# A change to a kernel

A Trainium2 kernel in raw Bass. Each change is traced through the code before it is run; then its result is given, and at the end why.

## The inputs

From the reference program:

~~~python
kernel_name = 'mk_prb_d1_jaxref_r8_616b84'
~~~

The reference program's inputs, by name, type and shape:

~~~text
L0_attn_x: float32 [4, 512, 128]
L0_attn_w_qkv: float32 [384, 128]
L0_attn_w_proj: float32 [128, 128]
L0_attn_b_proj: float32 [128]
L0_attn_rel_bias_table: float32 [32, 16]
L0_ffn_q_nw: float32 [255, 128]
L0_ffn_q_nb: float32 [255]
L0_ffn_q_w1: float32 [256, 128, 16]
L0_ffn_q_b1: float32 [256, 16]
L0_ffn_q_w2: float32 [256, 16, 128]
L0_ffn_q_b2: float32 [256, 128]
L0_ffn_k_nw: float32 [255, 128]
L0_ffn_k_nb: float32 [255]
L0_ffn_k_w1: float32 [256, 128, 16]
L0_ffn_k_b1: float32 [256, 16]
L0_ffn_k_w2: float32 [256, 16, 128]
L0_ffn_k_b2: float32 [256, 128]
L0_ffn_v_nw: float32 [255, 128]
L0_ffn_v_nb: float32 [255]
L0_ffn_v_w1: float32 [256, 128, 16]
L0_ffn_v_b1: float32 [256, 16]
L0_ffn_v_w2: float32 [256, 16, 128]
L0_ffn_v_b2: float32 [256, 128]
L0_ffn_f_nw: float32 [255, 128]
L0_ffn_f_nb: float32 [255]
L0_ffn_f_w1: float32 [256, 128, 16]
L0_ffn_f_b1: float32 [256, 16]
L0_ffn_f_w2: float32 [256, 16, 128]
L0_ffn_f_b2: float32 [256, 128]
~~~

## The kernel

This version passes the check below. Parts that the changes do not touch are left out, as marked.

~~~python
from contextlib import ExitStack
import concourse.bass as bass
from concourse import mybir
F32 = mybir.dt.float32
F32R = mybir.dt.float32r
BF16 = mybir.dt.bfloat16
I32 = mybir.dt.int32
ALU = mybir.AluOpType
ACT = mybir.ActivationFunctionType
X = mybir.AxisListType.X
P = 128
NB, NS = 4, 512
KT = NS // P
NT = NB * KT
H, D = 16, 8
HG = 4
HR = P // HG
NG = H // HG
BUCKETS = 32
SAT = 96
WIN = P + 2 * SAT
STRIP = 2 * NS - P
LEAVES, LW, NODES = 256, 16, 256
LB = P // LW
BLK = LEAVES // LB
TILES = NT + BLK
GT = 4
GROUPS = TILES // GT
GPS = GROUPS // NG
NTREE = 3
TF = 3
ROW = P + 1
WROW = 2 * P + 1
U = HG * KT
LAG = 4
SLOTS = U + LAG
WEIGH_AT = 5
STAGES = [(1, "x0"), (3, "h0"), (5, "m0"), (6, "x1"), (8, "y0"), (9, "h1"), (11, "m1"), (13, "x2"), (15, "y1"),
          (17, "h2"), (18, "m2"), (19, "y2")]
EPS_LN, EPS_SD = 1e-5, 1e-5
LOWEST = -3.0e38
C_ID, C_LQ, C_LK, C_HEAD, C_ONE, C_LEAF, C_B8, C_T, C_REV, C_N = 0, 128, 129, 130, 134, 138, 139, 171, 219, 347
CREDIT = {"ks": 1, "km": 1, "max": 2, "acc": 1, "osb": 1, "pv": 8, "p2": 17, "ot": 1, "pr": 1, "at": 1, "ex": 2,
          "yl": 1, "hr": 1, "hh": 1, "hm": 1, "mk": 1, "yy": 1, "st": 16,
          "f_xs": 2, "f_h": 2, "f_hr": 2, "f_hm": 2, "f_y": 2, "f_yl": 2, "f_st0": 16, "f_st1": 16}
FG = 4
F_PE = "x0 x1 h0 m0 x2 h1 m1 x3 y0 h2 m2 y1 h3 m3 y2 y3".split()
F_DVE = "x0 x1 x2 m0 x3 m1 y0 m2 y1 m3 y2 y3".split()
def window(kt):
    return max(0, P * kt - SAT), min(NS, P * kt + P + SAT)
def stages(tree, g, at):
    return [] if tree is None else [(what[0], GPS * g + int(what[1])) for slot_, what in STAGES if slot_ == at]
def backward(a):
    (step, n), (one, cols) = a.ap
    return bass.AP(tensor=a.tensor, offset=a.offset + one * (cols - 1), ap=[[step, n], [-one, cols]])
def build(nc, x, wq, wk, wv, wp, bp, table, onehot, cf, cb, nw, nb, wl, b2, out):
    bias_hi = nc.dram_tensor("bias_hi", [H, 2 * NS], F32).ap()
    bias_lo = nc.dram_tensor("bias_lo", [H, 2 * NS], F32).ap()
    bias_bf = nc.dram_tensor("bias_bf", [H, 2 * NS], BF16).ap()
    xs = [nc.dram_tensor(f"xs{t}", [TILES * P, ROW], F32).ap() for t in range(2)]
    ys = [nc.dram_tensor(f"ys{t}", [TILES * P, P], F32).ap() for t in range(NTREE)]
    ctx = ExitStack()
    with ctx:
        def sb(name, shape, dt=F32):
            return ctx.enter_context(nc.sbuf_tensor(name, shape, dt))
        xnT = sb("xnT", [P, NB * NS])
# ... lines 67 to 79 left out
        acc = sb("acc", [P, NT, P])
# ... lines 81 to 89 left out
        xr = sb("xr", [P, NT, ROW])
        yt = sb("yt", [P, NTREE, NT, P])
# ... lines 92 to 96 left out
        yl = sb("yl", [P, GT, P])
        slot = sb("slot", [P, NTREE + 1, NT], I32)
        leaf = sb("leaf", [P, NTREE + 1, NT], I32)
        ew = sb("ew", [P, (NTREE + 1) * TILES], I32)
        st = sb("st", [P, 8, NT])
        whole = sb("whole", [P, NT + BLK], I32)
        sm = sb("sm", [P, 5, TILES])
        flat = lambda a: a.rearrange("p a b -> p (a b)")
        t1, t2, t3 = flat(pt[:, 0]), flat(pt[:, 1]), flat(yt[:, 0])
        xn2T = flat(yt[:, 1])
        end = strip[:].rearrange("p a b -> p (a b)").bitcast(F32)
        tok = lambda a: a.rearrange("p (t c) -> p t c", c=P)
        f_hi = km[0:H, 0, 0:2].rearrange("p a b -> p (a b)")
# ... lines 110 to 113 left out
        b_ex, b_pT = (ks[:], flat(mx[:])), (osb[:], attT[:])
        f_wt = end[:, 0:FG * GT * WROW].rearrange("p (q t c) -> p q t c", q=FG, c=WROW)
        f_xl = end[:, FG * GT * WROW:FG * GT * (WROW + ROW)].rearrange("p (q t c) -> p q t c", q=FG, c=ROW)
        f_xTs, f_hr, f_hm, f_yl = (tuple(pt[:, k // 2, k % 2 * 2 + i].rearrange("p (t c) -> p t c", c=P)
                                         for i in range(2)) for k in range(4))
        ps = ctx.enter_context(nc.psum_tensor("ps", [P, 8, NS], F32))
        OB, WB = 4, 6
        BB = {"x": 5, "h": 5, "m": 7, "y": 7}
        PJ = (1, 0)
        bank = lambda i: ps[:, i, :]
        S = {n: ctx.enter_context(nc.semaphore(n)) for n in (
            "d_x d_c d_w d_u d_b d_f d_z d_n d_sc z_mx "
            "tick rt_in rt_out ones ln_sub ln_sq ln_out xT_ps xT_sb tab_ps tab_sb v_ps v_sb lg bit oh5 rk rt id wsc "
            "proj p1 mt p2 pv ot at pr h ex osb ats vr qs ks km max qs2 rc norm acc "
            "ld0 ld1 st xT xTs hh hr mk hm yy yl "
            "fx0 fx1 fx2 fx3 fw0 fw1 fw2 fw3 f_st0 f_st1 f_x f_xs f_h f_hr f_m f_hm f_y f_yl "
            "g_y g_b g_o0 g_o1 g_o2 g_o3 t_ps t_sb s_ps s_mx s_ex pT_ps pT_sb o_ps y_sb y_add dv d_out").split()}
        LD = [S["ld0"], S["ld1"]]
        FX, FW = ([S[f"{n}{q}"] for q in range(FG)] for n in ("fx", "fw"))
        FST = [S["f_st0"], S["f_st1"]]
        block = ctx.enter_context(nc.Block())
        def f_weights(eng, m, q, tiles):
            for k in tiles:
                e = eng.value_load(ew[0:1, bass.ds(m * GT + (TF * TILES + k), 1)], min_val=0, max_val=4 * BLK - 1)
                eng.dma_start(f_wt[:, q, k, :], wl[bass.ds(e, 1), :, :].rearrange("a p c -> p (a c)")).then_inc(FW[q], 16)
        @block.sync
        def _(sp):
            for n, k in CREDIT.items():
                sp.sem_inc(S[n], k)
            sp.dma_start(acc[:], x.rearrange("b (t p) c -> p (b t) c", p=P)).then_inc(S["d_x"], 16)
            sp.dma_start(cst[:], cf).then_inc(S["d_c"], 16)
            sp.dma_start(cbt[:], cb).then_inc(S["d_c"], 16)
            for i, t in enumerate((xTs, hr)):
                sp.dma_start(flat(t[0:BUCKETS]), onehot[:, i * NS:(i + 1) * NS]).then_inc(S["d_f"], 16)
            sp.dma_start(tab_s, table).then_inc(S["d_f"], 16)
            sp.dma_start(bpb, bass.AP(tensor=bp.tensor, offset=0, ap=[[0, P], [1, P]])).then_inc(S["d_w"], 16)
            for dst, src in ((wv_s, wv), (wp_s, wp), (wq_s, wq), (wk_s, wk)):
                sp.dma_start(dst[:], src).then_inc(S["d_w"], 16)
            for i, bucket in enumerate((BUCKETS // 2 - 1, BUCKETS - 1)):
                sp.dma_start(far[:, i, :], bass.AP(tensor=table.tensor, offset=bucket * H, ap=[[0, P], [1, H]])
                             ).then_inc(S["d_w"], 16)
            sp.wait_ge(S["z_mx"], 1)
            n = 3
            zeros = flat(mx[:])[:, 0:n * ROW].unsqueeze(1).to_broadcast([P, TILES // n, n * ROW])
            for t in range(2):
                sp.dma_start(xs[t].rearrange("(p a r) c -> p a (r c)", p=P, r=n),
                             zeros).then_inc(S["d_z"], 16)
            sp.wait_ge(S["tab_sb"], 3)
            sp.dma_start(bias_hi, f_hi.bitcast(F32)).then_inc(S["d_b"], 16)
            sp.dma_start(bias_lo, f_lo.bitcast(F32)).then_inc(S["d_b"], 16)
            sp.dma_start(bias_bf, f_bf).then_inc(S["d_b"], 16)
            sp.wait_ge(S["d_b"], 48)
            for dst, tab in ((u_hi, bias_hi), (u_lo, bias_lo)):
                sp.dma_start(dst[:].bitcast(F32), bass.AP(tensor=tab.tensor, offset=NS - P - SAT,
                                                          ap=[[1, P], [2 * NS, H], [1, WIN]])).then_inc(S["d_u"], 16)
            sp.dma_start(strip[:], bass.AP(tensor=bias_bf.tensor, offset=0,
                                           ap=[[1, P], [2 * NS, H], [1, STRIP]])).then_inc(S["d_u"], 16)
            sp.wait_ge(S["ln_out"], 2)
            sp.dma_start(t3[:, 0:3 * NODES].rearrange("p (a n) -> p a n", n=NODES), nw[:, 0:3, :]).then_inc(S["d_n"], 16)
            sp.dma_start(t3[:, 3 * NODES:6 * NODES].rearrange("p (a n) -> p a n", n=NODES),
                         bass.AP(tensor=nb.tensor, offset=0, ap=[[0, P], [NODES, 3], [1, NODES]])).then_inc(S["d_n"], 16)
            def load(t, m, par, n):
                for k in range(GT):
                    e = sp.value_load(ew[0:1, bass.ds(n * GT + k, 1)], min_val=0, max_val=4 * BLK - 1)
                    sp.dma_start(wt[:, par, k, :], wl[bass.ds(e, 1), :, :].rearrange("a p c -> p (a c)")).then_inc(LD[par], 16)
                sp.dma_start(xl[:, par], xs[t % 2][bass.ds(m * GT * P, GT * P), :].rearrange("(t p) c -> p t c", p=P)
                             ).then_inc(LD[par], 16)
            def store(t, m, n):
                sp.wait_ge(S["yl"], n + 1 + CREDIT["yl"])
                sp.dma_start(ys[t][bass.ds(m * GT * P, GT * P), :].rearrange("(t p) c -> p t c", p=P), yl[:]
                             ).then_inc(S["st"], 16)
            def tree(t, n0, following):
                with sp.Fori(0, GROUPS // 2 - 1) as i:
                    for par in range(2):
                        m = i * 2 + par
                        store(t, m, m + n0)
                        load(t, m + 2, par, m + (n0 + 2))
                if following is not None:
                    sp.wait_ge(S["d_sc"], 16 * NT * (following + 1))
                for par in range(2):
                    store(t, GROUPS - 2 + par, n0 + GROUPS - 2 + par)
                    if following is not None:
                        load(following, par, par, n0 + GROUPS + par)
            def f_rows(m, q):
                sp.dma_start(f_xl[:, q], xs[TF % 2][bass.ds(m * GT * P, GT * P), :].rearrange("(t p) c -> p t c", p=P)
                             ).then_inc(FX[q], 16)
            sp.wait_ge(S["d_sc"], 16 * NT)
            load(0, 0, 0, 0)
            load(0, 1, 1, 1)
            for t in range(NTREE):
                tree(t, t * GROUPS, t + 1 if t + 1 < NTREE else None)
            sp.wait_ge(S["acc"], NB + CREDIT["acc"])
            sp.dma_start(end[:, 0:NODES], nw[:, TF, :]).then_inc(S["d_n"], 16)
            sp.dma_start(end[:, NODES:2 * NODES], bass.AP(tensor=nb.tensor, offset=TF * NODES, ap=[[0, P], [1, NODES]])
                         ).then_inc(S["d_n"], 16)
            sp.wait_ge(S["id"], TF + 1)
            for q in range(FG):
                f_weights(sp, q, q, range(GT))
            sp.wait_ge(S["d_sc"], 16 * NT * (TF + 1))
            for q in range(FG):
                f_rows(q, q)
            def f_store(m, q):
                sp.wait_ge(S["f_yl"], m + 1 + CREDIT["f_yl"])
                sp.dma_start(ys[0][bass.ds(m * GT * P, GT * P), :].rearrange("(t p) c -> p t c", p=P), f_yl[q % 2]
                             ).then_inc(FST[q % 2], 16)
            with sp.Fori(0, GROUPS // FG - 1) as i:
# ... lines 220 to 226 left out
            for q in range(FG):
                f_store(GROUPS - FG + q, q)
            for b in range(NB):
                sp.wait_ge(S[f"g_o{b}"], 16 * KT)
                sp.dma_start(out[b].rearrange("(t p) c -> p t c", p=P), acc[:, b * KT:(b + 1) * KT, :]).then_inc(S["d_out"], 16)
            sp.wait_ge(S["d_out"], 16 * NB)
        @block.gpsimd
        def _(pool):
            pool.memset(flat(mx[:]), 0.0).then_inc(S["z_mx"], 1)
            pool.memset(xr[:, :, P:ROW], 0.0).then_inc(S["ones"], 1)
            pool.memset(v_aug[:].rearrange("p a b c d -> p (a b c d)"), 1.0).then_inc(S["ones"], 1)
            def scatter(t):
                pool.wait_ge(S["id"], t + 1)
                if t >= 2:
                    pool.wait_ge(S["mk"], GROUPS * (t - 1) + CREDIT["mk"])
                for k in range(NT):
                    pool.indirect_dma_start(out=xs[t % 2][:, :], out_offset=bass.IndirectOffsetOnAxis(ap=slot[:, t, k:k + 1], axis=0),
                                            in_=xr[:, k, :], in_offset=None).then_inc(S["d_sc"], 16)
                pool.wait_ge(S["d_sc"], 16 * NT * (t + 1))
            def fetch(dst, src, idx, op, done):
                pool.indirect_dma_start(out=dst, out_offset=None, in_=src[:, :],
                                        in_offset=bass.IndirectOffsetOnAxis(ap=idx, axis=0), compute_op=op).then_inc(done, 16)
            def gather(t, dst):
                pool.wait_ge(S["st"], 16 * GROUPS * (t + 1) + CREDIT["st"])
                for src, idx, g, op in ((ys[t], slot, "g_y", ALU.bypass), (b2, leaf, "g_b", ALU.add)):
                    for k in range(NT):
                        fetch(dst[:, k, :], src, idx[:, t, k:k + 1], op, S[g])
                    pool.wait_ge(S[g], 16 * NT * (t + 1))
            pool.wait_ge(S["d_z"], 32)
            for t in range(NTREE):
                scatter(t)
            for t in range(NTREE):
                gather(t, yt[:, t])
            scatter(TF)
            pool.wait_ge(S["y_add"], 1)
            for k in range(NT):
                fetch(acc[:, k, :], b2, leaf[:, TF, k:k + 1], ALU.add, S["g_b"])
            pool.wait_ge(S["g_b"], 16 * NT * (TF + 1))
            for q in range(2):
                pool.wait_ge(FST[q], 16 * (GROUPS // 2) + CREDIT["f_st0"])
            for k in range(NT):
                fetch(acc[:, k, :], ys[0], slot[:, TF, k:k + 1], ALU.add, S[f"g_o{k // KT}"])
        @block.vector
        def _(dve):
            V = nc.vector
            count = [0]
            def then(ins):
                count[0] += 1
                ins.then_inc(S["dv"], 1)
                dve.wait_ge(S["dv"], count[0])
            col = lambda c, n=1: cst[:, c:c + n]
            lg_bank = lambda k: bank(k).rearrange("p (t n) -> p t n", n=NODES)
            def norm(src, dst, k, diff, sq):
                then(V.tensor_reduce(st[:, k, :], src, X, ALU.add))
                then(V.tensor_scalar(st[:, k, :], st[:, k, :], -1.0 / P, None, ALU.mult))
                V.tensor_tensor(diff, src, st[:, k, :].unsqueeze(2).to_broadcast([P, NT, P]), ALU.add).then_inc(S["ln_sub"], 1)
                dve.wait_ge(S["ln_sq"], k // 2 + 1)
                then(V.tensor_reduce(st[:, k + 1, :], sq, X, ALU.add))
            def inverse_root(k, nth):
                v, r, e = st[:, k, :], st[:, 6, :], st[:, 7, :]
                dve.wait_ge(S["rt_in"], nth)
                dve.wait_ge(S["rt_out"], nth)
                then(V.reciprocal(r, st[:, 5, :]))
                then(V.tensor_tensor(e, r, r, ALU.mult))
                then(V.tensor_tensor(e, e, v, ALU.mult))
                then(V.tensor_scalar(e, e, -0.5, 1.5, ALU.mult, ALU.add))
                then(V.tensor_tensor(v, r, e, ALU.mult))
            dve.wait_ge(S["d_x"], 16)
            norm(acc[:], None, 0, tok(t1), tok(t2))
            V.tensor_scalar(st[:, 1, :], st[:, 1, :], 1.0 / P, EPS_LN, ALU.mult, ALU.add).then_inc(S["rt_in"], 1)
            inverse_root(1, 1)
            V.tensor_tensor(tok(t1), tok(t1), st[:, 1, :].unsqueeze(2).to_broadcast([P, NT, P]), ALU.mult).then_inc(S["ln_out"], 1)
            dve.wait_ge(S["ln_out"], 1)
            norm(tok(t1), None, 2, tok(t3), tok(t2))
            V.tensor_scalar(st[:, 3, :], st[:, 3, :], 1.0 / (P - 1), None, ALU.mult).then_inc(S["rt_in"], 1)
            dve.wait_ge(S["rt_out"], 2)
            then(V.tensor_scalar(st[:, 6, :], st[:, 5, :], 1e-18, None, ALU.max))
            then(V.reciprocal(st[:, 6, :], st[:, 6, :]))
            then(V.tensor_tensor(st[:, 6, :], st[:, 6, :], st[:, 3, :], ALU.mult))
            then(V.tensor_tensor(st[:, 6, :], st[:, 6, :], st[:, 5, :], ALU.add))
            V.tensor_scalar(st[:, 3, :], st[:, 6, :], 0.5, EPS_SD, ALU.mult, ALU.add).then_inc(S["rt_in"], 1)
            inverse_root(3, 3)
            V.tensor_tensor(xr[:, :, 0:P], tok(t3), st[:, 3, :].unsqueeze(2).to_broadcast([P, NT, P]), ALU.mult).then_inc(S["ln_out"], 1)
            dve.wait_ge(S["tab_ps"], 1)
            rev = ps[0:H, WB - 1:WB + 1, :]
            two = lambda a: a.rearrange("p (a b) -> p a b", a=2)
            V.tensor_copy(two(f_hi), rev).then_inc(S["tab_sb"], 1)
            dve.wait_ge(S["tab_sb"], 1)
            V.tensor_tensor(two(f_lo), rev, two(f_hi).bitcast(F32), ALU.subtract).then_inc(S["tab_sb"], 1)
            V.tensor_copy(two(f_bf), rev).then_inc(S["tab_sb"], 1)
            dve.wait_ge(S["d_w"], 16 * 7)
            dve.wait_ge(S["d_c"], 32)
            V.tensor_copy(rev_r[:], col(C_REV, P)).then_inc(S["wsc"], 1)
            V.tensor_scalar(wq_s[:], wq_s[:], float(D) ** -0.5, None, ALU.mult).then_inc(S["wsc"], 1)
            V.tensor_tensor(acc[:], acc[:], bpb.unsqueeze(1).to_broadcast([P, NT, P]), ALU.add).then_inc(S["wsc"], 1)
            dve.wait_ge(S["ones"], 2)
            def route(t, nbv, bits, work):
                wb = work.bitcast(BF16)
                part = lambda a, n: wb[:, a * NT:(a + n) * NT].rearrange("p (t n) -> p t n", n=n)
                for k in range(8):
                    dve.wait_ge(S["lg"], 8 * t + k + 1)
                    V.tensor_tensor(bits[:, 2 * k:2 * k + 2, :], lg_bank(k), nbv.unsqueeze(1).to_broadcast([P, 2, NODES]),
                                    ALU.is_gt).then_inc(S["bit"], 1)
                dve.wait_ge(S["bit"], 8 * t + 8)
                at, here = 0, None
                for lv in range(5):
                    n = 1 << lv
                    nxt = part(at, 2 * n).rearrange("p t (j two) -> p t j two", two=2)
                    b = bits[:, :, n - 1:2 * n - 1]
                    if lv == 0:
                        V.tensor_scalar(nxt[:, :, :, 0], b, -1.0, 1.0, ALU.mult, ALU.add)
                        then(V.tensor_copy(nxt[:, :, :, 1], b))
                    else:
                        then(V.tensor_tensor(nxt[:, :, :, 1], here, b, ALU.mult))
                        then(V.tensor_tensor(nxt[:, :, :, 0], here, nxt[:, :, :, 1], ALU.subtract))
                    here, at = part(at, 2 * n), at + 2 * n
                dve.sem_inc(S["oh5"], 1)
                low = bits[:, :, 127:255]
                for n, nm in ((64, 2.0), (32, 4.0)):
                    kids = low.rearrange("p t (j two) -> p t j two", two=2)
                    dif, nxt = part(at, n), part(at + n, n)
                    then(V.tensor_tensor(dif, kids[:, :, :, 1], kids[:, :, :, 0], ALU.subtract))
                    then(V.scalar_tensor_tensor(dif, dif, nm, bits[:, :, n - 1:2 * n - 1], ALU.add, ALU.mult))
                    then(V.tensor_tensor(nxt, dif, kids[:, :, :, 0], ALU.add))
                    low, at = nxt, at + 2 * n
                then(V.tensor_tensor(low, low, col(C_B8, BLK).unsqueeze(1).to_broadcast([P, NT, BLK]), ALU.add))
                then(V.tensor_tensor(low, low, here, ALU.mult))
                then(V.tensor_reduce(st[:, 4, :], low, X, ALU.add))
                then(V.tensor_scalar(leaf[:, t, :], st[:, 4, :], float(LEAVES * t), None, ALU.add))
                then(V.tensor_scalar(whole[:, 0:NT], leaf[:, t, :], LB - 1, None, ALU.bitwise_and))
                if t:
                    dve.wait_ge(S["d_sc"], 16 * NT * t)
                V.tensor_copy(xr[:, :, P], whole[:, 0:NT])
                dve.wait_ge(S["rk"], t + 1)
                c = lambda i, n=BLK: sm[:, i, 0:n]
                then(V.tensor_scalar(whole[:, NT:NT + BLK], ps[:, 1, 0:BLK], float(P - 1), None, ALU.add))
                then(V.tensor_scalar(whole[:, NT:NT + BLK], whole[:, NT:NT + BLK], -P, None, ALU.bitwise_and))
                then(V.tensor_copy(c(0), whole[:, NT:NT + BLK]))
                V.memset(c(2), 1.0)
                then(V.memset(c(3), 0.0))
                then(V.tensor_tensor_scan(c(3), c(2), c(0), 0.0, ALU.mult, ALU.add))
                then(V.tensor_tensor(c(1), c(3), c(0), ALU.subtract))
                rows = work[:, 32 * NT:64 * NT].rearrange("p (t n) -> p t n", n=BLK)
                V.tensor_tensor(rows, bank(0).rearrange("p (t n) -> p t n", n=BLK),
                                c(1).unsqueeze(1).to_broadcast([P, NT, BLK]), ALU.add).then_inc(S["rt"], 1)
                dve.wait_ge(S["rt"], t + 1)
                then(V.tensor_tensor(rows, rows, here, ALU.mult))
                then(V.tensor_reduce(st[:, 5, :], rows, X, ALU.add))
                V.tensor_copy(slot[:, t, :], st[:, 5, :])
                past = wb[:, 62 * NT:62 * NT + TILES * BLK].rearrange("p (t n) -> p t n", n=BLK)
                then(V.tensor_tensor(past, c(3).unsqueeze(1).to_broadcast([P, TILES, BLK]),
                                     col(C_T, TILES).unsqueeze(2).to_broadcast([P, TILES, BLK]), ALU.is_le))
                then(V.tensor_reduce(c(4, TILES), past, X, ALU.add))
                then(V.tensor_scalar(ew[:, t * TILES:(t + 1) * TILES], c(4, TILES), float(BLK - 1), float(BLK * t),
                                     ALU.min, ALU.add))
                dve.sem_inc(S["id"], 1)
            bits_a = yt[:, 2].rearrange("p a b -> p (a b)").bitcast(BF16).rearrange("p (t n) -> p t n", n=NODES)
            dve.wait_ge(S["d_n"], 32)
            nbs = t3[:, 3 * NODES:6 * NODES]
            then(V.tensor_scalar(nbs, nbs, -1.0, None, ALU.mult))
            dve.wait_ge(S["xT_sb"], 4)
            for t in range(NTREE):
                route(t, nbs[:, t * NODES:(t + 1) * NODES], bits_a, t1)
            def split_q(n, par):
                dve.wait_ge(S["h"], 2 * n + 2)
                V.scalar_tensor_tensor(qs[:, par], qs[:, par].bitcast(F32), col(C_LQ), bank(PJ[0]), ALU.mult, ALU.add
                                       ).then_inc(S["qs"], 1)
            def split_k(n, par):
                dve.wait_ge(S["h"], 2 * n + 1)
                dve.wait_ge(S["km"], HG * n + 1)
                V.scalar_tensor_tensor(ks[:], ks[:], col(C_LK), bank(PJ[1]), ALU.mult, ALU.add).then_inc(S["ks"], 1)
                dve.wait_ge(S["ks"], n + 1 + CREDIT["ks"])
                for j in range(HG):
                    V.tensor_scalar(km[:, par, j], ks[:], col(C_HEAD + j), col(C_ONE + j), ALU.mult, ALU.add
                                    ).then_inc(S["km"], 1)
            def row_max(n, g, u):
                qt, j = divmod(u, HG)
                dve.wait_ge(S["p1"], U * n + u + 1)
                dve.sem_inc(S["tick"], 1)
                b0 = P * qt
                V.tensor_tensor_reduce(out=bank(u % 2), in0=bank(u % 2), in1=strip[:, HG * g + j, b0:b0 + NS],
                                       scale=1.0, scalar=LOWEST, op0=ALU.add, op1=ALU.max,
                                       accum_out=mx[:, qt, HR * j + 24:HR * j + 25]).then_inc(S["max"], 1)
            def sub_max(n, par):
                dve.wait_ge(S["mt"], n + 1)
                V.tensor_tensor(qs[:, par], qs[:, par].bitcast(F32), bank(WB), ALU.subtract).then_inc(S["qs2"], 1)
            def normalise(n, b, g):
                dve.wait_ge(S["ot"], n + 1 + CREDIT["ot"])
                if g == 0:
                    dve.wait_ge(S["at"], b + CREDIT["at"])
                o = bank(WB).rearrange("p (t j r) -> p t j r", t=KT, r=HR)
                V.reciprocal(rc[:], o[:, :, :, D]).then_inc(S["rc"], 1)
                dve.wait_ge(S["rc"], n + 1)
                a = att[:, :, g * HG * D:(g + 1) * HG * D].rearrange("p t (j d) -> p t j d", d=D)
                V.tensor_tensor(a, o[:, :, :, 0:D], rc[:].unsqueeze(3).to_broadcast([P, KT, HG, D]), ALU.mult
                                ).then_inc(S["norm"], 1)
            def add_out(b):
                dve.wait_ge(S["pr"], b + 1 + CREDIT["pr"])
                a = acc[:, bass.ds(b * KT, KT), :]
                V.tensor_tensor(a, a, bank(WB).rearrange("p (t c) -> p t c", c=P), ALU.add).then_inc(S["acc"], 1)
            def stage(k, n):
                if k == "m":
                    dve.wait_ge(S["mk"], n + 1 + CREDIT["mk"])
                    dve.wait_ge(S["hr"], n + 1 + CREDIT["hr"])
                    dve.wait_ge(S["yy"], n + CREDIT["yy"])
                    V.scalar_tensor_tensor(flat(hm[:]), bank(BB[k]), col(C_LEAF), flat(hr[:]), ALU.is_equal, ALU.mult
                                           ).then_inc(S["hm"], 1)
                elif k == "y":
                    dve.wait_ge(S["yy"], n + 1 + CREDIT["yy"])
                    dve.wait_ge(S["st"], 16 * n + CREDIT["st"])
                    V.tensor_copy(flat(yl[:]), bank(BB[k])).then_inc(S["yl"], 1)
            def step(b, g, nxt, tree):
                n = b * NG + g
                par = g % 2
                sub_max(n, par)
                if nxt:
                    split_k(n + 1, 1 - par)
                    split_q(n + 1, 1 - par)
                if g > 0:
                    normalise(n - 1, b, g - 1)
                for slot_ in range(SLOTS):
                    if slot_ >= LAG and nxt:
                        row_max(n + 1, nxt[1], slot_ - LAG)
                    for k, i in stages(tree, g, slot_):
                        stage(k, tree * GROUPS + i)
                if g == NG - 1:
                    normalise(n, b, g)
                    add_out(b)
# ... lines 455 to 465 left out
            for i in range(NT + 3):
                if i < NT:
                    dve.wait_ge(S["s_ps"], i + 1)
                    V.tensor_reduce(st[:, 6, i:i + 1], bank(i % 2), X, ALU.max, negate=True).then_inc(S["s_mx"], 1)
                if i >= 3:
                    r = i - 3
                    dve.wait_ge(S["o_ps"], r + 1)
                    then(V.reciprocal(st[:, 7, r:r + 1], st[:, 5, r:r + 1]))
                    V.scalar_tensor_tensor(xr[:, r, 0:P], ps[:, OB + r % KT, 0:P], st[:, 7, r:r + 1],
                                           xr[:, r, 0:P], ALU.mult, ALU.add).then_inc(S["y_sb"], 1)
            dve.wait_ge(S["y_sb"], NT)
            V.tensor_tensor(acc[:], acc[:], xr[:, :, 0:P], ALU.add).then_inc(S["y_add"], 1)
            dve.wait_ge(S["d_n"], 64)
            nbf = end[:, NODES:2 * NODES]
            then(V.tensor_scalar(nbf, nbf, -1.0, None, ALU.mult))
# ... lines 481 to 501 left out
        def _(act):
            A = nc.scalar
            def root(nth, k):
                act.wait_ge(S["rt_in"], nth)
                A.activation(st[:, 5, :], st[:, k, :], ACT.Sqrt).then_inc(S["rt_out"], 1)
            for k, (src, dst) in enumerate(((t1, t2), (t3, t2))):
                act.wait_ge(S["ln_sub"], k + 1)
                A.activation(dst, src, ACT.Square).then_inc(S["ln_sq"], 1)
                if k == 0:
                    root(1, 1)
# ... lines 512 to 514 left out
            for k in range(4):
                act.wait_ge(S["xT_ps"], k + 1)
                A.activation(xnT[:, k * NS:(k + 1) * NS], bank(k), ACT.Copy).then_inc(S["xT_sb"], 1)
            for k in range(4):
                act.wait_ge(S["v_ps"], k + 1)
                A.activation(flat(v_all[:, 4 * k:4 * k + 4, :]), bank(k), ACT.Copy).then_inc(S["v_sb"], 1)
            for k in range(4):
                act.wait_ge(S["xT_ps"], 4 + k + 1)
                A.activation(xn2T[:, k * NS:(k + 1) * NS], bank(4 + k), ACT.Copy).then_inc(S["xT_sb"], 1)
            def high(n, which, par):
                act.wait_ge(S["proj"], 2 * n + 2 - which)
                if which == 0:
                    act.wait_ge(S["p2"], U * n + 1)
                    A.activation(qs[:, par], bank(PJ[0]), ACT.Copy).then_inc(S["h"], 1)
                else:
                    act.wait_ge(S["km"], HG * n + 1)
                    A.activation(ks[:].bitcast(F32R), bank(PJ[1]), ACT.Copy).then_inc(S["h"], 1)
            def values(n, b, g, par):
                act.wait_ge(S["pv"], KT * n + 4)
                A.activation(v_aug[:, par, :, :, 0:D],
                             v_all[:, bass.ds(b * KT, KT), g * HG * D:(g + 1) * HG * D].rearrange("p t (j d) -> p t j d", d=D),
                             ACT.Copy).then_inc(S["vr"], 1)
            def exps(n, g, u):
                kt, j = divmod(u, HG)
                act.wait_ge(S["p2"], U * n + u + 1 + CREDIT["p2"])
                act.wait_ge(S["pv"], KT * n + kt - 1 + CREDIT["pv"])
                lo, hi = window(kt)
                cuts = [(a, b_, c) for a, b_, c in ((0, lo, far[:, 1, HG * g + j:HG * g + j + 1]), (lo, hi, 0.0),
                                                    (hi, NS, far[:, 0, HG * g + j:HG * g + j + 1])) if b_ > a]
                for a, b_, c in cuts:
                    last = A.activation(pt[:, kt % 2, j, a:b_], ps[:, 2 + u % 2, a:b_], ACT.Exp, bias=c)
                last.then_inc(S["ex"], 1)
            def stage(k, n, par):
                if k == "x":
                    act.wait_ge(S["xT"], n + 1)
                    act.wait_ge(S["hh"], n + CREDIT["hh"])
                    A.activation(flat(xTs[:]), bank(BB[k]), ACT.Copy).then_inc(S["xTs"], 1)
                elif k == "h":
                    act.wait_ge(S["hh"], n + 1 + CREDIT["hh"])
                    act.wait_ge(S["hm"], n + CREDIT["hm"])
                    for i in range(GT):
                        last = A.activation(hr[:, i, :], ps[:, BB[k], i * P:(i + 1) * P], ACT.Relu, bias=wt[:, par, i, 2 * P:WROW])
                    last.then_inc(S["hr"], 1)
            def step(b, g, nxt, tree):
                n = b * NG + g
                if nxt:
                    high(n + 1, 1, 1 - g % 2)
                for slot_ in range(SLOTS):
                    if slot_ < U:
                        exps(n, g, slot_)
                    if slot_ == 0 and nxt:
                        high(n + 1, 0, 1 - g % 2)
                    if slot_ == 10 and nxt:
                        values(n + 1, nxt[0], nxt[1], (g + 1) % 2)
                    for k, i in stages(tree, g, slot_):
                        stage(k, tree * GROUPS + i, i % 2)
                act.wait_ge(S["pv"], KT * n + KT + CREDIT["pv"])
                act.wait_ge(S["ot"], n + CREDIT["ot"])
                A.activation(osb[:], bank(OB), ACT.Copy).then_inc(S["osb"], 1)
                if g == NG - 1:
                    act.wait_ge(S["at"], b + 1 + CREDIT["at"])
                    act.wait_ge(S["pr"], b + CREDIT["pr"])
                    A.activation(attT[:], bank(WB), ACT.Copy).then_inc(S["ats"], 1)
            act.wait_ge(S["ones"], 2)
            high(0, 1, 0)
            high(0, 0, 0)
            values(0, 0, 0, 0)
            act.wait_ge(S["d_b"], 48)
            act.wait_ge(S["wsc"], 3)
            with act.Fori(0, NTREE) as b:
                for g in range(NG):
# ... lines 586 to 604 left out
            for k in range(4):
                act.wait_ge(S["xT_ps"], 8 + k + 1)
                A.activation(xnT[:, k * NS:(k + 1) * NS], bank(4 + k), ACT.Copy).then_inc(S["xT_sb"], 1)
            def f_hidden(i, q):
                m = i * FG + q
                act.wait_ge(S["f_h"], m + 1 + CREDIT["f_h"])
                act.wait_ge(S["f_hm"], m - 1 + CREDIT["f_hm"])
                for k in range(GT):
                    last = A.activation(f_hr[q % 2][:, k, :], ps[:, 2 + q % 2, k * P:(k + 1) * P], ACT.Gelu,
                                        bias=f_wt[:, q, k, 2 * P:WROW])
                last.then_inc(S["f_hr"], 1)
            def f_next(i, q):
                act.wait_ge(S["f_y"], i * FG + (q + 1 + CREDIT["f_y"]))
                f_weights(act, i * FG + (q + FG), q, range(GT // 2, GT))
# ... lines 619 to 625 left out
            for q in range(FG):
                f_hidden(GROUPS // FG - 1, q)
        @block.tensor
        def _(pe):
            T = nc.tensor
            ident = cst[:, C_ID:C_ID + P]
            quarter = lambda b_, k: ps[:, b_, k * P:(k + 1) * P]
            pe.wait_ge(S["d_f"], 48)
            for i, t in enumerate((xTs, hr)):
                b_ = WB - 1 + i
                last = T.matmul(ps[0:H, b_, :], tab_s, flat(t[0:BUCKETS]), start=True, stop=True)
            last.then_inc(S["tab_ps"], 1)
            pe.wait_ge(S["tab_sb"], 3)
            pe.wait_ge(S["d_c"], 32)
            def transposes(src, b0, done):
                for k in range(4):
                    for i in range(4):
                        last = T.transpose(quarter(b0 + k, i), src(4 * k + i), ident)
                    last.then_inc(S[done], 1)
            pe.wait_ge(S["ln_out"], 1)
            transposes(lambda i: tok(t1)[:, i, :], 0, "xT_ps")
            pe.wait_ge(S["d_w"], 16 * 7)
            pe.wait_ge(S["xT_sb"], 4)
            for k in range(4):
                for i in range(4):
                    last = T.matmul(quarter(k, i), xnT[:, (4 * k + i) * P:(4 * k + i + 1) * P], wv_s[:], start=True, stop=True)
                last.then_inc(S["v_ps"], 1)
            pe.wait_ge(S["ln_out"], 2)
            transposes(lambda i: xr[:, i, 0:P], 4, "xT_ps")
            def logits(t, src, w):
                for k in range(8):
                    for i in range(2):
                        last = T.matmul(ps[:, k, i * NODES:(i + 1) * NODES], src[:, (2 * k + i) * P:(2 * k + i + 1) * P], w,
                                        start=True, stop=True)
                    last.then_inc(S["lg"], 1)
            def ranks(t, work):
                wb = work.bitcast(BF16)
                o = wb[:, 30 * NT:62 * NT].rearrange("p (t n) -> p t n", n=BLK)
                tri, ones = cbt[:, 0], cbt[:, 1]
                pe.wait_ge(S["oh5"], t + 1)
                T.matmul(bank(0), tri, wb[:, 30 * NT:62 * NT], start=True, stop=False)
                for i in range(NT - 1):
                    T.matmul(ps[:, 0, (i + 1) * BLK:], ones, o[:, i:i + 1, :].to_broadcast([P, NT - 1 - i, BLK]),
                             start=False, stop=i == NT - 2)
                for i in range(NT):
                    last = T.matmul(ps[:, 1, 0:BLK], ones, o[:, i, :], start=i == 0, stop=i == NT - 1)
                last.then_inc(S["rk"], 1)
            pe.wait_ge(S["v_sb"], 4)
            pe.wait_ge(S["xT_sb"], 8)
            pe.wait_ge(S["d_n"], 32)
            for t in range(NTREE):
                if t:
                    pe.wait_ge(S["rt"], t)
                logits(t, xn2T, t3[:, t * NODES:(t + 1) * NODES])
                ranks(t, t1)
            def project(n, b, g, which):
                T.matmul(bank(PJ[which]), (wq_s, wk_s)[which][:, g, :], xnT[:, bass.ds(b * NS, NS)], start=True, stop=True
                         ).then_inc(S["proj"], 1)
            def scores_q(n, u, par):
                qt, j = divmod(u, HG)
                if u == 0:
                    pe.wait_ge(S["qs"], n + 1)
                if u < HG:
                    pe.wait_ge(S["km"], HG * n + j + 1 + CREDIT["km"])
                pe.wait_ge(S["max"], U * n + u - 1 + CREDIT["max"])
                T.matmul(bank(u % 2), qs[:, par, qt * P:(qt + 1) * P], backward(km[:, par, j, :]), start=True, stop=True
                         ).then_inc(S["p1"], 1)
            def scores_k(n, g, u, par):
                kt, j = divmod(u, HG)
                if u == 0:
                    pe.wait_ge(S["qs2"], n + 1)
                pe.wait_ge(S["ex"], U * n + u - 1 + CREDIT["ex"])
                lo, hi = window(kt)
                u0 = lo - P * kt + SAT
                T.matmul(bank(2 + u % 2), km[:, par, j, kt * P:(kt + 1) * P], qs[:, par, :], start=True, stop=False)
                for half, stop in ((u_hi, False), (u_lo, True)):
                    last = T.matmul(ps[:, 2 + u % 2, lo:hi], rev_r[:], half[:, HG * g + j, u0:u0 + hi - lo], start=False, stop=stop)
                last.then_inc(S["p2"], 1)
            def weigh(n, kt, par):
                pe.wait_ge(S["ex"], U * n + HG * kt + HG + CREDIT["ex"])
                if kt == 0:
                    pe.wait_ge(S["vr"], n + 1)
                    pe.wait_ge(S["osb"], n + CREDIT["osb"])
                for j in range(HG):
                    last = T.matmul(ps[HR * j:HR * j + HR, OB, :], v_aug[:, par, kt, j, :], pt[:, kt % 2, j, :],
                                    start=kt == 0, stop=kt == KT - 1)
                last.then_inc(S["pv"], 1)
            def max_rows(n, b, g):
                pe.wait_ge(S["max"], U * n + U + CREDIT["max"])
                if g == 0:
                    pe.wait_ge(S["acc"], b + CREDIT["acc"])
                elif g == 1:
                    pe.wait_ge(S["qs2"], n)
                else:
                    pe.wait_ge(S["norm"], n - 1)
                for k in range(KT):
                    last = T.transpose(quarter(WB, k), mx[:, k, :], ident)
                last.then_inc(S["mt"], 1)
            def tokens_first(n, g_is_last):
                pe.wait_ge(S["osb"], n + 1 + CREDIT["osb"])
                if g_is_last:
                    pe.wait_ge(S["norm"], n)
                else:
                    pe.wait_ge(S["qs2"], n + 2)
                for k in range(KT):
                    last = T.transpose(quarter(WB, k), osb[:, k * P:(k + 1) * P], ident)
                last.then_inc(S["ot"], 1)
            def output(b):
                pe.wait_ge(S["norm"], b * NG + NG)
                for k in range(KT):
                    last = T.transpose(quarter(WB, k), att[:, k, :], ident)
                last.then_inc(S["at"], 1)
                pe.wait_ge(S["ats"], b + 1)
                for k in range(KT):
                    last = T.matmul(quarter(WB, k), attT[:, k * P:(k + 1) * P], wp_s[:], start=True, stop=True)
                last.then_inc(S["pr"], 1)
# ... lines 742 to 763 left out
            def step(b, g, nxt, tree):
                n = b * NG + g
                par = g % 2
                max_rows(n, b, g)
                if nxt:
                    project(n + 1, nxt[0], nxt[1], 1)
                for slot_ in range(SLOTS):
                    if slot_ < U:
                        scores_k(n, g, slot_, par)
                    if slot_ == 0 and nxt:
                        project(n + 1, nxt[0], nxt[1], 0)
                    if slot_ == 2 and g > 0:
                        tokens_first(n - 1, False)
                    if slot_ >= LAG and nxt:
                        scores_q(n + 1, slot_ - LAG, 1 - par)
                    if slot_ >= WEIGH_AT and (slot_ - WEIGH_AT) % HG == 0:
                        weigh(n, (slot_ - WEIGH_AT) // HG, par)
                    for k, i in stages(tree, g, slot_):
                        stage(k, tree * GROUPS + i, tree * (GROUPS // 2) + i // 2, i % 2)
                if g == NG - 1:
                    tokens_first(n, True)
                    output(b)
            pe.wait_ge(S["wsc"], 3)
            pe.wait_ge(S["rt"], NTREE)
            project(0, 0, 0, 1)
            project(0, 0, 0, 0)
            for u in range(U):
                scores_q(0, u, 0)
            pe.wait_ge(S["d_u"], 48)
            with pe.Fori(0, NTREE) as b:
                for g in range(NG):
                    step(b, g, (b, g + 1) if g + 1 < NG else (b + 1, 0), b)
            for g in range(NG):
                step(NB - 1, g, (NB - 1, g + 1) if g + 1 < NG else None, None)
            pe.wait_ge(S["acc"], NB + CREDIT["acc"])
            pe.wait_ge(S["g_b"], 16 * NT * 3)
            pe.wait_ge(S["yl"], NTREE * GROUPS + CREDIT["yl"])
            for t in range(8):
                for i in range(KT):
                    last = T.transpose(quarter(t, i), yt[:, t % 2, t // 2 * KT + i, :], ident)
                last.then_inc(S["t_ps"], 1)
            pe.wait_ge(S["t_sb"], 8)
            qT, kT = flat(pt[:, 0]), flat(pt[:, 1])
            def b_scores(i):
                if i >= 2:
                    pe.wait_ge(S["s_ex"], i - 1)
                T.matmul(bank(i % 2), qT[:, i * P:(i + 1) * P], kT[:, i // KT * NS:(i // KT + 1) * NS], start=True, stop=True
                         ).then_inc(S["s_ps"], 1)
            def b_weigh(i):
                pe.wait_ge(S["pT_sb"], i + 1)
                if i >= KT:
                    pe.wait_ge(S["y_sb"], i - KT + 1)
                for k in range(KT):
                    last = T.matmul(quarter(OB + i % KT, 0), b_pT[i % 2][:, k * P:(k + 1) * P], yt[:, 2, i // KT * KT + k, :],
                                    start=k == 0, stop=k == KT - 1)
                last.then_inc(S["o_ps"], 1)
# ... lines 820 to 828 left out
                if i + 2 < NT:
                    b_scores(i + 2)
                if i >= 1:
                    b_weigh(i - 1)
            b_weigh(NT - 1)
            pe.wait_ge(S["y_sb"], NT)
            transposes(lambda i: xr[:, i, 0:P], 4, "xT_ps")
            pe.wait_ge(S["xT_sb"], 12)
            pe.wait_ge(S["d_n"], 64)
            logits(TF, xnT, end[:, 0:NODES])
            ranks(TF, end[:, 3072:5120])
            pe.wait_ge(S["rt"], TF + 1)
            with pe.Fori(0, GROUPS // FG) as i:
                for what in F_PE:
                    q = int(what[1])
                    m, par = i * FG + q, q % 2
                    if what[0] == "x":
                        pe.wait_ge(FX[q], i * 16 + 16)
                        pe.wait_ge(S["f_xs"], m - 1 + CREDIT["f_xs"])
# ... lines 848 to 868 left out
def bucket_of(distance):
    import numpy as np
    edges = np.array([1, 2, 3, 4, 5, 6, 7, 8, 12, 16, 23, 32, 46, 64, 91])
    return (distance > 0) * (BUCKETS // 2) + np.searchsorted(edges, np.abs(distance), side="right")
# ... lines 873 to 890 left out
def kernel(**inp):
# ... lines 892 to 898 left out
    def spread(w_part, parts):
        o = np.zeros((P, NG, HG, HR), np.float32)
        v = w_part.T.reshape(P, NG, HG, D)
        for k in range(parts):
            o[:, :, :, k * D:(k + 1) * D] = v
        return o.reshape(P, NG, P)
    trees = "qkvf"
    get = lambda t, n: a[f"L0_ffn_{t}_{n}"]
    nw = np.zeros((P, 4, NODES), np.float32)
    nb = np.zeros((4, NODES), np.float32)
    wl = np.zeros((4, BLK, P, WROW), np.float32)
    b2 = np.zeros((4 * LEAVES, P), np.float32)
# ... lines 911 to 924 left out
    args = [nc.dram_tensor(f"in_{k}", v.shape, mybir.dt.from_np(v.dtype), kind="ExternalInput").ap() for k, v in arrays.items()]
    out = nc.dram_tensor("out", (NB, NS, P), F32, kind="ExternalOutput").ap()
# ... lines 927 to 930 left out
~~~

## The check

Each version is built for the chip and then run in the instruction-level simulator with its race detector on. The run must end, and the outputs must be finite and agree with the reference within bounds. A version can fail by a data race, a semaphore race, a deadlock, NaN or inf, wrong values, a read of memory that it has not written, or a refusal by the build. The simulator fills memory that was never written with NaN and refuses most reads of bytes that still belong to an earlier tile.

## Change 1, to the kernel above

~~~diff
--- before.py
+++ after.py
@@ -25,6 +25,7 @@
 BLK = LEAVES // LB
 TILES = NT + BLK
 GT = 4
+LOGIT_BANKS = (2, 3, 4, 5, 6, 7, 0, 1)
 GROUPS = TILES // GT
 GPS = GROUPS // NG
 NTREE = 3
@@ -123,7 +124,7 @@
         bank = lambda i: ps[:, i, :]
         S = {n: ctx.enter_context(nc.semaphore(n)) for n in (
             "d_x d_c d_w d_u d_b d_f d_z d_n d_sc z_mx "
-            "tick rt_in rt_out ones ln_sub ln_sq ln_out xT_ps xT_sb tab_ps tab_sb v_ps v_sb lg bit oh5 rk rt id wsc "
+            "sl tick rt_in rt_out ones ln_sub ln_sq ln_out xT_ps xT_sb tab_ps tab_sb v_ps v_sb lg bit oh5 rk rt id wsc "
             "proj p1 mt p2 pv ot at pr h ex osb ats vr qs ks km max qs2 rc norm acc "
             "ld0 ld1 st xT xTs hh hr mk hm yy yl "
             "fx0 fx1 fx2 fx3 fw0 fw1 fw2 fw3 f_st0 f_st1 f_x f_xs f_h f_hr f_m f_hm f_y f_yl "
@@ -162,16 +163,16 @@
             sp.dma_start(bias_hi, f_hi.bitcast(F32)).then_inc(S["d_b"], 16)
             sp.dma_start(bias_lo, f_lo.bitcast(F32)).then_inc(S["d_b"], 16)
             sp.dma_start(bias_bf, f_bf).then_inc(S["d_b"], 16)
+            sp.wait_ge(S["ln_out"], 2)
+            sp.dma_start(t3[:, 0:3 * NODES].rearrange("p (a n) -> p a n", n=NODES), nw[:, 0:3, :]).then_inc(S["d_n"], 16)
+            sp.dma_start(t3[:, 3 * NODES:6 * NODES].rearrange("p (a n) -> p a n", n=NODES),
+                         bass.AP(tensor=nb.tensor, offset=0, ap=[[0, P], [NODES, 3], [1, NODES]])).then_inc(S["d_n"], 16)
             sp.wait_ge(S["d_b"], 48)
             for dst, tab in ((u_hi, bias_hi), (u_lo, bias_lo)):
                 sp.dma_start(dst[:].bitcast(F32), bass.AP(tensor=tab.tensor, offset=NS - P - SAT,
                                                           ap=[[1, P], [2 * NS, H], [1, WIN]])).then_inc(S["d_u"], 16)
             sp.dma_start(strip[:], bass.AP(tensor=bias_bf.tensor, offset=0,
                                            ap=[[1, P], [2 * NS, H], [1, STRIP]])).then_inc(S["d_u"], 16)
-            sp.wait_ge(S["ln_out"], 2)
-            sp.dma_start(t3[:, 0:3 * NODES].rearrange("p (a n) -> p a n", n=NODES), nw[:, 0:3, :]).then_inc(S["d_n"], 16)
-            sp.dma_start(t3[:, 3 * NODES:6 * NODES].rearrange("p (a n) -> p a n", n=NODES),
-                         bass.AP(tensor=nb.tensor, offset=0, ap=[[0, P], [NODES, 3], [1, NODES]])).then_inc(S["d_n"], 16)
             def load(t, m, par, n):
                 for k in range(GT):
                     e = sp.value_load(ew[0:1, bass.ds(n * GT + k, 1)], min_val=0, max_val=4 * BLK - 1)
@@ -189,6 +190,7 @@
                         store(t, m, m + n0)
                         load(t, m + 2, par, m + (n0 + 2))
                 if following is not None:
+                    sp.wait_ge(S["id"], following + 1)
                     sp.wait_ge(S["d_sc"], 16 * NT * (following + 1))
                 for par in range(2):
                     store(t, GROUPS - 2 + par, n0 + GROUPS - 2 + par)
@@ -197,12 +199,13 @@
             def f_rows(m, q):
                 sp.dma_start(f_xl[:, q], xs[TF % 2][bass.ds(m * GT * P, GT * P), :].rearrange("(t p) c -> p t c", p=P)
                              ).then_inc(FX[q], 16)
+            sp.wait_ge(S["id"], 1)
             sp.wait_ge(S["d_sc"], 16 * NT)
             load(0, 0, 0, 0)
             load(0, 1, 1, 1)
             for t in range(NTREE):
                 tree(t, t * GROUPS, t + 1 if t + 1 < NTREE else None)
-            sp.wait_ge(S["acc"], NB + CREDIT["acc"])
+            sp.wait_ge(S["max"], U * NB * NG + CREDIT["max"])
             sp.dma_start(end[:, 0:NODES], nw[:, TF, :]).then_inc(S["d_n"], 16)
             sp.dma_start(end[:, NODES:2 * NODES], bass.AP(tensor=nb.tensor, offset=TF * NODES, ap=[[0, P], [1, NODES]])
                          ).then_inc(S["d_n"], 16)
@@ -236,7 +239,7 @@
             pool.memset(xr[:, :, P:ROW], 0.0).then_inc(S["ones"], 1)
             pool.memset(v_aug[:].rearrange("p a b c d -> p (a b c d)"), 1.0).then_inc(S["ones"], 1)
             def scatter(t):
-                pool.wait_ge(S["id"], t + 1)
+                pool.wait_ge(S["sl"], t + 1)
                 if t >= 2:
                     pool.wait_ge(S["mk"], GROUPS * (t - 1) + CREDIT["mk"])
                 for k in range(NT):
@@ -246,17 +249,25 @@
             def fetch(dst, src, idx, op, done):
                 pool.indirect_dma_start(out=dst, out_offset=None, in_=src[:, :],
                                         in_offset=bass.IndirectOffsetOnAxis(ap=idx, axis=0), compute_op=op).then_inc(done, 16)
-            def gather(t, dst):
+            def gather_b2(t):
+                for k in range(NT):
+                    fetch(yt[:, t, k, :], b2, leaf[:, t, k:k + 1], ALU.bypass, S["g_b"])
+            def gather(t):
+                pool.wait_ge(S["g_b"], 16 * NT * (t + 1))
                 pool.wait_ge(S["st"], 16 * GROUPS * (t + 1) + CREDIT["st"])
-                for src, idx, g, op in ((ys[t], slot, "g_y", ALU.bypass), (b2, leaf, "g_b", ALU.add)):
-                    for k in range(NT):
-                        fetch(dst[:, k, :], src, idx[:, t, k:k + 1], op, S[g])
-                    pool.wait_ge(S[g], 16 * NT * (t + 1))
+                for k in range(NT):
+                    fetch(yt[:, t, k, :], ys[t], slot[:, t, k:k + 1], ALU.add, S["g_y"])
+                pool.wait_ge(S["g_y"], 16 * NT * (t + 1))
             pool.wait_ge(S["d_z"], 32)
+            scatter(0)
+            scatter(1)
+            pool.wait_ge(S["id"], NTREE)
+            gather_b2(0)
+            gather_b2(1)
+            scatter(2)
+            gather_b2(2)
             for t in range(NTREE):
-                scatter(t)
-            for t in range(NTREE):
-                gather(t, yt[:, t])
+                gather(t)
             scatter(TF)
             pool.wait_ge(S["y_add"], 1)
             for k in range(NT):
@@ -323,8 +334,8 @@
             def route(t, nbv, bits, work):
                 wb = work.bitcast(BF16)
                 part = lambda a, n: wb[:, a * NT:(a + n) * NT].rearrange("p (t n) -> p t n", n=n)
-                for k in range(8):
-                    dve.wait_ge(S["lg"], 8 * t + k + 1)
+                for nth, k in enumerate(LOGIT_BANKS):
+                    dve.wait_ge(S["lg"], 8 * t + nth + 1)
                     V.tensor_tensor(bits[:, 2 * k:2 * k + 2, :], lg_bank(k), nbv.unsqueeze(1).to_broadcast([P, 2, NODES]),
                                     ALU.is_gt).then_inc(S["bit"], 1)
                 dve.wait_ge(S["bit"], 8 * t + 8)
@@ -354,9 +365,6 @@
                 then(V.tensor_reduce(st[:, 4, :], low, X, ALU.add))
                 then(V.tensor_scalar(leaf[:, t, :], st[:, 4, :], float(LEAVES * t), None, ALU.add))
                 then(V.tensor_scalar(whole[:, 0:NT], leaf[:, t, :], LB - 1, None, ALU.bitwise_and))
-                if t:
-                    dve.wait_ge(S["d_sc"], 16 * NT * t)
-                V.tensor_copy(xr[:, :, P], whole[:, 0:NT])
                 dve.wait_ge(S["rk"], t + 1)
                 c = lambda i, n=BLK: sm[:, i, 0:n]
                 then(V.tensor_scalar(whole[:, NT:NT + BLK], ps[:, 1, 0:BLK], float(P - 1), None, ALU.add))
@@ -373,6 +381,9 @@
                 then(V.tensor_tensor(rows, rows, here, ALU.mult))
                 then(V.tensor_reduce(st[:, 5, :], rows, X, ALU.add))
                 V.tensor_copy(slot[:, t, :], st[:, 5, :])
+                if t:
+                    dve.wait_ge(S["d_sc"], 16 * NT * t)
+                V.tensor_copy(xr[:, :, P], whole[:, 0:NT]).then_inc(S["sl"], 1)
                 past = wb[:, 62 * NT:62 * NT + TILES * BLK].rearrange("p (t n) -> p t n", n=BLK)
                 then(V.tensor_tensor(past, c(3).unsqueeze(1).to_broadcast([P, TILES, BLK]),
                                      col(C_T, TILES).unsqueeze(2).to_broadcast([P, TILES, BLK]), ALU.is_le))
@@ -652,8 +663,8 @@
                 last.then_inc(S["v_ps"], 1)
             pe.wait_ge(S["ln_out"], 2)
             transposes(lambda i: xr[:, i, 0:P], 4, "xT_ps")
-            def logits(t, src, w):
-                for k in range(8):
+            def logits(src, w, banks=LOGIT_BANKS):
+                for k in banks:
                     for i in range(2):
                         last = T.matmul(ps[:, k, i * NODES:(i + 1) * NODES], src[:, (2 * k + i) * P:(2 * k + i + 1) * P], w,
                                         start=True, stop=True)
@@ -673,11 +684,17 @@
             pe.wait_ge(S["v_sb"], 4)
             pe.wait_ge(S["xT_sb"], 8)
             pe.wait_ge(S["d_n"], 32)
+            nws = [t3[:, t * NODES:(t + 1) * NODES] for t in range(NTREE)]
+            logits(xn2T, nws[0])
             for t in range(NTREE):
-                if t:
-                    pe.wait_ge(S["rt"], t)
-                logits(t, xn2T, t3[:, t * NODES:(t + 1) * NODES])
+                if t + 1 < NTREE:
+                    pe.wait_ge(S["bit"], 8 * t + 8)
+                    logits(xn2T, nws[t + 1], LOGIT_BANKS[0:4])
                 ranks(t, t1)
+                if t + 1 < NTREE:
+                    logits(xn2T, nws[t + 1], LOGIT_BANKS[4:6])
+                    pe.wait_ge(S["rt"], t + 1)
+                    logits(xn2T, nws[t + 1], LOGIT_BANKS[6:8])
             def project(n, b, g, which):
                 T.matmul(bank(PJ[which]), (wq_s, wk_s)[which][:, g, :], xnT[:, bass.ds(b * NS, NS)], start=True, stop=True
                          ).then_inc(S["proj"], 1)
@@ -796,7 +813,7 @@
             for g in range(NG):
                 step(NB - 1, g, (NB - 1, g + 1) if g + 1 < NG else None, None)
             pe.wait_ge(S["acc"], NB + CREDIT["acc"])
-            pe.wait_ge(S["g_b"], 16 * NT * 3)
+            pe.wait_ge(S["g_y"], 16 * NT * 3)
             pe.wait_ge(S["yl"], NTREE * GROUPS + CREDIT["yl"])
             for t in range(8):
                 for i in range(KT):
@@ -835,7 +852,7 @@
             transposes(lambda i: xr[:, i, 0:P], 4, "xT_ps")
             pe.wait_ge(S["xT_sb"], 12)
             pe.wait_ge(S["d_n"], 64)
-            logits(TF, xnT, end[:, 0:NODES])
+            logits(xnT, end[:, 0:NODES])
             ranks(TF, end[:, 3072:5120])
             pe.wait_ge(S["rt"], TF + 1)
             with pe.Fori(0, GROUPS // FG) as i:
~~~

### Trace

1. Hunks in order.
 - `LOGIT_BANKS = (2, 3, 4, 5, 6, 7, 0, 1)`: a bank order for the logits.
 - New semaphore `sl`.
 - SP: the two `d_n` loads into `t3` (= `yt[:, 0]`) move ahead of the `d_b` wait and the `d_u` loads.
 - SP: new waits on `id` before weight indices in `ew` are read for trees 0, 1 and 2.
 - SP: the wait before writing `end` (alias of `strip`) changes from `acc` to `max`.
 - Pool: `scatter` waits `sl` instead of `id`.
 - Pool: `gather` splits. `gather_b2` writes `yt[:, t]` from `b2` by bypass, counted on `g_b`. `gather` then adds `ys[t]`, counted on `g_y`. The order of calls changes.
 - DVE `route`: bank order; the `xr[:, :, P]` copy moves after the `slot` copy and increments `sl`.
 - PE: `logits` loses its `t` argument and takes banks; logits of tree t+1 are spread around `ranks(t)`.
 - PE: the wait before the `yt` transposes is `g_y` instead of `g_b`. The last `logits` call is adapted.

2. Logit order. PE increments `lg` once per bank in the order 2,3,4,5,6,7,0,1. DVE uses `for nth, k in enumerate(LOGIT_BANKS)` with `8 * t + nth + 1`. For t=0 the first wait is 1 and reads bank 2; the last is 8 and reads bank 1. For t=1, PE posts 9..12 for banks 2-5, 13..14 for 6-7, 15..16 for 0-1. The `bits` slice is indexed by k, so the token mapping is unchanged. The counts agree.

3. Can PE overwrite a logit bank that DVE still reads? Before banks 2-5 of tree 1, PE waits `bit >= 8`, which all eight DVE compares of tree 0 have incremented. Banks 6-7 come after that same wait. Banks 0-1 hold `ranks(0)`; DVE reads bank 1 in the `ps[:, 1, 0:BLK]` scalar op, completed through `then`, and bank 0 in the `rows` op that increments `rt`. PE waits `rt >= t + 1` before rewriting 0-1. While DVE reads banks 0-1, PE is in banks 6-7, so there is no same-bank overlap. `ranks(t)` writes 0-1 only after `oh5`, which follows all compares. Closed by the `rt` wait. For t=2 no further logits are issued and PE later waits `rt >= NTREE`.

4. Can DVE and PE deadlock here? DVE in route(0) needs `rk >= 1`; PE issues banks 2-5 after `bit >= 8`, then `ranks(0)` after `oh5 >= 1`, both already reached by DVE without `rk`. PE's `rt >= 1` comes from DVE after `rk`. Route(1) then receives lg 9..16. No cycle.

5. Moved `d_n` loads. SP earlier waits `tab_sb >= 3`, and DVE produces `tab_sb` after its `ln_out` 2 increment, so `ln_out >= 2` is reachable. At that point DVE has finished reading `tok(t3)`, and ACT's Square of `t3` was awaited through `ln_sq`. `d_n` reaches 32 from exactly two transfers, waited in full by DVE and PE. Safe.

6. `sl`. DVE writes `slot[:, t, :]`, then waits `d_sc >= 16*NT*t`, then copies `whole` into `xr[:, :, P]` with `.then_inc(S["sl"], 1)`. Is `slot` complete when `sl` fires? Both are on the strict FIFO VectorE queue, and the increment fires on completion of the later instruction. `leaf` was completed earlier by `then`. `whole[:, 0:NT]` survives, since later writes go to `NT:NT + BLK`. Route(1) waits d_sc 256, from scatter(0) on `sl` 1; route(2) waits 512, from scatter(1) on `sl` 2. Pool issues both before its `id >= 3` wait, so there is no cycle.

7. `ew` readers. `d_sc` no longer implies `id`, but SP adds `wait_ge(S["id"], 1)` and `id >= following + 1`; tree TF already has `id >= TF + 1`. `id` is incremented after the `then` on the `ew` write. Closed.

8. `end` on `strip`. The last strip reader is `row_max`, one `max` increment each: U*NB*NG = 16*4*4 = 256, plus credit 2. The wait is 258, so every read is finished.

9. `gather_b2` destinations. `yt[:, 0]` held tree weights and biases, `yt[:, 1]` held `xn2T`, `yt[:, 2]` held `bits_a`. Pool waits `id >= NTREE` = 3 first; by then all three routes and all their logits have completed. The early overwrite is ordered against every printed reader.

10. The `g_b` counting. Pool issues `gather_b2(0)` (16 transfers, +16 each, 256), `gather_b2(1)` (to 512), then `scatter(2)`, then `gather_b2(2)` (to 768). Between them are waits on `sl`, `mk` and `d_sc`, none on `g_b`. Only afterwards does `gather(0)` run `pool.wait_ge(S["g_b"], 16 * NT * (t + 1))` = 256, with transfers of `gather_b2(2)` possibly in flight. Which increments can meet 256? By the count on `g_b` alone, a mix: for example 15 engines' shares from `gather_b2(0)` plus some from `gather_b2(1)` or (2).

11. Does the Pool queue order these completions? The Trainium skill's DMA page says that two DMAs in flight sharing one semaphore let a wait for the first pass early, because the later one's engine completions fill the count, and that the same queue does not order transfers. Does `scatter(2)`'s own wait help? It waits `d_sc >= 768`, which counts scatter transfers. `mk` from tree 0 does not depend on `g_b`. The 768 wait in `gather(2)` counts everything.

12. Was this so before? The old `gather` waited for each tree's full total before issuing the next on `g_b`. Elsewhere the code separates in-flight batches: `g_o0`..`g_o3` for the final gathers, `f_st0`/`f_st1` for alternating stores. The partial counts are new.

13. What an early pass would touch: `fetch(yt[:, t, k, :], ys[t], ..., ALU.add, S["g_y"])` is an accumulating read-modify-write of the bytes the bypass writes. In a likely timing the `b2` rows land long before `st` reaches its target, so the numbers may be right.

14. `g_y`: each `gather(t)` waits its full running total before the next, so 256, 512, 768 are unambiguous. PE's `g_y >= 768` covers all three adds, each of which follows its wait on `g_b`.

15. Weighing. The bank reorder, `sl`, `id`, `max` and the moved loads close. The likely fault is the pair of partial waits on `g_b` at 256 and 512. If ambiguous, the wait is so on every schedule. The expected first report is a semaphore race at `gather(0)`; the doubt is whether the detector treats Pool-queue transfers as completing in order.

Verdict before the run: it fails with a semaphore race (chance of passing: 24 in 100).

### Result

The version passed the check.

## Why change 1 passed

A near version failed with a data race:

~~~text
RaceCondition: Single-core race (core 0)
READ(ew) without proper synchronization with prior op WRITE(ew) which is DVE instruction #78, but this READ is only synchronized with DVE instructions through #75.
Prior Instruction I-2383 : DVE TensorScalarPtr wait:S[dv]>=51 out=[dt.int32@ew_set:[[192, 128], [1, 48]]] in=[dt.float32@sm_set+192:[[240, 128], [1, 48]], 31, 0] op0=AluOpType.min reverse0=False op1=AluOpType.add reverse1=False apply_transpose=False is_tensor_scalar_addr=False is_scalar_tensor_tensor=False is_tensor_tensor_scan=False negate_second_output=False  update:S[dv]++1
[cut]
~~~

From that version to this one:

~~~diff
--- before.py
+++ after.py
@@ -191,4 +191,5 @@
                         load(t, m + 2, par, m + (n0 + 2))
                 if following is not None:
+                    sp.wait_ge(S["id"], following + 1)
                     sp.wait_ge(S["d_sc"], 16 * NT * (following + 1))
                 for par in range(2):
@@ -199,4 +200,5 @@
                 sp.dma_start(f_xl[:, q], xs[TF % 2][bass.ds(m * GT * P, GT * P), :].rearrange("(t p) c -> p t c", p=P)
                              ).then_inc(FX[q], 16)
+            sp.wait_ge(S["id"], 1)
             sp.wait_ge(S["d_sc"], 16 * NT)
             load(0, 0, 0, 0)
@@ -256,4 +258,5 @@
                 for k in range(NT):
                     fetch(yt[:, t, k, :], ys[t], slot[:, t, k:k + 1], ALU.add, S["g_y"])
+                pool.wait_ge(S["g_y"], 16 * NT * (t + 1))
             pool.wait_ge(S["d_z"], 32)
             scatter(0)
@@ -811,5 +814,5 @@
                 step(NB - 1, g, (NB - 1, g + 1) if g + 1 < NG else None, None)
             pe.wait_ge(S["acc"], NB + CREDIT["acc"])
-            pe.wait_ge(S["g_b"], 16 * NT * 3)
+            pe.wait_ge(S["g_y"], 16 * NT * 3)
             pe.wait_ge(S["yl"], NTREE * GROUPS + CREDIT["yl"])
             for t in range(8):
~~~

The easiest break was the read of `ew`. Before the change `scatter(t)` waited on `id`, so SP's `d_sc` wait also covered the `ew` write. Now it waits on `sl`, which the `xr[:, :, P]` copy raises before `ew` is written. Before tree 0 SP's `value_load` of `ew` therefore needs its own wait, `sp.wait_ge(S["id"], 1)`; the change also adds `sp.wait_ge(S["id"], following + 1)` inside `tree`. DVE raises `id` only after the `ew` write completes under `then`.

The near version lacked both. Its message says the read is ordered through DVE instruction #75, while the write is #78. Counting back from the write (reduce, `past`, `xr` copy) puts #75 at the copy that raises `sl`. The 48-wide write ending in `31, 0` with no offset shown is tree 0's, so the second hunk is the one the message shows; the first adds no ordering that the code lacked. Before it loads tree 1 or 2, SP has waited in `store` on `yl`, which DVE raises only after all three routes; for tree 2 Pool's wait `id >= NTREE` before `scatter(2)` orders the read as well.

The deciding rule, from the message and the code: a wait orders only what preceded the increment it counts. The repair's other two hunks, the `g_y` wait in `gather` and PE's wait on `g_y` in place of `g_b`, are not what this message shows; step 14 says what they order. The other changes close as in steps 2 to 6, 8 and 9, apart from the `g_b` waits discussed below.

The trace in hindsight. Step 7 held the decisive check and closed it correctly, though "`d_sc` no longer implies `id`" is false for tree 2. The forecast went wrong in step 15, at `pool.wait_ge(S["g_b"], 16 * NT * (t + 1))`. Steps 10 and 11 describe the count on `g_b`, but not what `scatter(2)`'s wait covers by the DMA page. Step 15 called the ambiguity a likely fault, one that holds "on every schedule", and, with a stated doubt, expected the checker to report it; the run reported nothing. Why the checker accepts it is not shown; likely it takes `scatter(2)`'s full wait `d_sc >= 768` to cover the `gather_b2(0)` and `gather_b2(1)` transfers issued before it on the same queue. No printed line settles that.

The passing version still has these waits. The Trainium skill's DMA page says two transfers sharing a semaphore can satisfy the earlier one's wait, and that one queue does not order them. By that rule the 256 and 512 counts on `g_b` alone do not show which batch landed; but the page also says that SWDGE posts the +1 on all 16 engines, each after every earlier write of that engine, so `scatter(2)`'s wait `d_sc >= 768` covers `gather_b2(0)` and `gather_b2(1)`. On a chip: not run.

To carry over. When a producer signals earlier on a new semaphore, list everything the old one covered by implication and find a wait for each remaining reader, as with `ew` here. A partial count over several DMAs in flight on one semaphore is a chip hazard by the DMA page, unless the DMAs it counts are already known complete, as Pool knows here from `scatter(2)`'s wait.
